# A change to a kernel

A Trainium2 kernel in raw Bass for eight cores. Each change is traced through the code before it is run; then its result is given, and at the end why.

## The inputs

From the reference program:

~~~python
kernel_name = 'mk_sandwich_d1_jaxref_1024_6b115f'
def setup_inputs(seed: int = 0):
    np.random.seed(seed)
    _w = jnp.asarray
    def _L0_attn_setup():
        import jax, jax.numpy as jnp
        import numpy as np
        N_HEADS = 16
        key = jax.random.key(seed)
        k_x, k_q, k_k, k_v, k_o = jax.random.split(key, 5)
        N, S, D = (8, 4096, 1024)
        scale = 0.02
        return {'x': jax.random.normal(k_x, (N, S, D), dtype=jnp.float32), 'Wq': jax.random.normal(k_q, (D, D), dtype=jnp.float32) * scale, 'Wk': jax.random.normal(k_k, (D, D), dtype=jnp.float32) * scale, 'Wv': jax.random.normal(k_v, (D, D), dtype=jnp.float32) * scale, 'Wo': jax.random.normal(k_o, (D, D), dtype=jnp.float32) * scale, 'bo': jnp.zeros((D,), dtype=jnp.float32)}
    _L0_attn_in = _L0_attn_setup()
    def _L0_ffn_setup():
        import jax, jax.numpy as jnp
        import numpy as np
        from jax import lax
        T, B, I, M, O = (256, 64, 1024, 1024, 1024)
        def _xavier(key, shape):
            fan_out, fan_in = shape
            limit = float(np.sqrt(6.0 / (fan_in + fan_out)))
            return jax.random.uniform(key, shape, jnp.float32, -limit, limit)
        key = jax.random.key(seed)
        ks = jax.random.split(key, 9)
        x = jax.random.normal(ks[0], (T, B, I), jnp.float32)
        return {'x': x, 'wf': _xavier(ks[1], (M, I)), 'uf': _xavier(ks[2], (M, M)), 'bf': jnp.zeros((M,), jnp.float32), 'wi': _xavier(ks[3], (M, I)), 'ui': _xavier(ks[4], (M, M)), 'bi': jnp.zeros((M,), jnp.float32), 'wc': _xavier(ks[5], (M, I)), 'uc': _xavier(ks[6], (M, M)), 'bc': jnp.zeros((M,), jnp.float32), 'wo': _xavier(ks[7], (O, I)), 'uo': _xavier(ks[8], (O, M)), 'bo': jnp.zeros((O,), jnp.float32), 'in_c': jnp.zeros((M,), jnp.float32)}
    _L0_ffn_in = _L0_ffn_setup()
    _d = {
        "L0_attn_x": _L0_attn_in["x"],
        "L0_attn_Wq": _L0_attn_in["Wq"],
        "L0_attn_Wk": _L0_attn_in["Wk"],
        "L0_attn_Wv": _L0_attn_in["Wv"],
        "L0_attn_Wo": _L0_attn_in["Wo"],
        "L0_attn_bo": _L0_attn_in["bo"],
        "L0_ffn_wf": _L0_ffn_in["wf"],
        "L0_ffn_uf": _L0_ffn_in["uf"],
        "L0_ffn_bf": _L0_ffn_in["bf"],
        "L0_ffn_wi": _L0_ffn_in["wi"],
        "L0_ffn_ui": _L0_ffn_in["ui"],
        "L0_ffn_bi": _L0_ffn_in["bi"],
        "L0_ffn_wc": _L0_ffn_in["wc"],
        "L0_ffn_uc": _L0_ffn_in["uc"],
        "L0_ffn_bc": _L0_ffn_in["bc"],
        "L0_ffn_wo": _L0_ffn_in["wo"],
        "L0_ffn_uo": _L0_ffn_in["uo"],
        "L0_ffn_bo": _L0_ffn_in["bo"],
        "L0_ffn_in_c": _L0_ffn_in["in_c"],
    }
    _x0 = _d["L0_attn_x"]
    _d["L0_attn_x"] = jax.random.normal(jax.random.fold_in(jax.random.key(seed), 1), (8, 4096, 1024), dtype=_x0.dtype)
    del _x0
    return _d
~~~

## The kernel

This version passes the check below. Parts that the changes do not touch are left out, as marked.

~~~python
import numpy as np
import ml_dtypes
import concourse.bass as bass
import concourse.mybir as mybir
from concourse.bass_utils import run_bass_kernel_spmd
F32 = mybir.dt.float32
BF16 = mybir.dt.bfloat16
AF = mybir.ActivationFunctionType
AL = mybir.AluOpType
AX = mybir.AxisListType.X
D = 1024
NB = 8
NT = 4
NCORES = 8
EPS = 1e-5
NG = 128
FW = ("wf", "uf", "wi", "ui", "wc", "uc", "wo2", "uo2")
def head_groups():
    return ([("V", 0, i % 4, i // 4) for i in range(8)]
            + [("K", 0, i // 2, i % 2) for i in range(8)]
            + [("Q", 0, i // 2, i % 2) for i in range(8)])
def fill(n, i):
    if n == NB - 1:
        return ("F", 0, i // 3, i % 3)
    if n == NB - 2:
        if i < 8:
            return ("V", n + 1, i // 2, i % 2)
        return ("K" if i < 16 else "Q", n + 1, i % 4, i // 4 % 2)
    tt, j = i // 6, i % 6
    if j < 2:
        return ("V", n + 1, tt, j)
    return ("KQ"[tt % 2], n + 1, j - 2, tt // 2)
def slot_groups(G):
    if G >= NG:
        return {128: [("Z", 7, 2, 0), ("Z", 7, 2, 1)],
                130: [("Z", 7, 3, 0), ("Z", 7, 3, 1)]}.get(G, [])
    n, s = G // 16, G % 16
    zt, zh = s // 4, s % 4
    first = zt * 6 + (0, 1, 2, 4)[zh]
    out = [fill(n, i) for i in range(first, first + (1 if zh < 2 else 2))]
    if zh < 2 and (zt >= 2 or n > 0):
        out.append(("Z", n - 1, 2 + zt, zh) if zt < 2 else ("Z", n, zt - 2, zh))
    if n == 6 and s in MV_SLOTS:
        out.append(("M", 0, MV_SLOTS[s], 0))
    return out
MV_SLOTS = {8: 1, 11: 0, 13: 2}
F0_SLOT = {}
for _s in range(16):
    for _k in [k for k in slot_groups(112 + _s) if k[0] == "F" and k[3] == 2]:
        F0_SLOT[_k[2]] = _s
BIG = head_groups() + [k for G in range(NG + 3) for k in slot_groups(G)]
BN = {k: b for b, k in enumerate(BIG)}
ACT_CNT = []
DVE_CNT = []
for _k in BIG:
    ACT_CNT.append((ACT_CNT[-1] if ACT_CNT else 0) + (_k[0] in "VKQF"))
    DVE_CNT.append((DVE_CNT[-1] if DVE_CNT else 0) + (_k[0] in "KQZM"))
def hpos(hq):
    if hq < 16:
        return (hq // 4) * 4 + (hq + 2) % 4
    return hq
def hq_xw(v, half):
    return 4 * v + half if v < 4 else 16 + 2 * (v - 4) + half
def hq_cu(tt, half):
    return 4 * tt + 2 + half
def build():
    nc = bass.Bass("TRN2", target_bir_lowering=False)
    def din(name, shape, dt=F32):
        return nc.dram_tensor(name, shape, dt, kind="ExternalInput").ap()
    def dscr(name, shape, dt):
        return nc.dram_tensor(name, shape, dt, kind="Internal").ap()
# ... lines 72 to 81 left out
    out_d = nc.dram_tensor("out", [32, 128, D], F32, kind="ExternalOutput").ap()
# ... lines 83 to 88 left out
    BASE = 16512
    pos = [BASE]
    def region(size):
        o = pos[0]
        pos[0] += size
        assert pos[0] <= 229368
        return o
    def at(name, shape, dt, off):
        return nc.alloc_sbuf_tensor_at(name, shape, dt, offset=off)
    oWQ, oWK, oWV, oWO = (region(16384) for _ in range(4))
    oQ0, oQ1, oK0, oK1 = (region(16384) for _ in range(4))
    oXZ = region(16384)
    oXLN = region(4096)
    oXT = region(16384)
    oVT = region(16384)
    oP = region(12288)
    oBO = region(4096)
    oXR = region(8192)
    oM = region(1728)
    oEXL = region(2048)
    wq, wk, wv, wo = (at(n, [128, 8192], BF16, o) for n, o in
                      (("wq", oWQ), ("wk", oWK), ("wv", oWV), ("wo", oWO)))
    qst = [at(f"qst{i}", [128, 8192], BF16, o) for i, o in enumerate((oQ0, oQ1))]
    kst = [at(f"kst{i}", [128, 8192], BF16, o) for i, o in enumerate((oK0, oK1))]
    xin = [at(f"xin{i}", [128, D], F32, oXZ + 4096 * i) for i in range(2)]
    zb = [at(f"zb{i}", [128, D], F32, oXZ + 8192 + 4096 * i) for i in range(2)]
    xln = [at(f"xln{i}", [128, D], BF16, oXLN + 2048 * i) for i in range(2)]
    xT = [at(f"xT{i}", [128, 4096], BF16, oXT + 8192 * i) for i in range(2)]
    vtok = [at(f"vtok{i}", [128, D], BF16, oVT + 2048 * i) for i in range(2)]
    vst = [at(f"vst{i}", [128, 16, 128], BF16, oVT + 4096 + 4096 * i) for i in range(3)]
    vhead = [at(f"vhead{i}", [128, D], BF16, oP + 2048 * i) for i in range(4)]
    xhead = [xin[0], xin[1], zb[0], zb[1]]
    p32 = [at(f"p32_{i}", [128, 512], F32, oP + 2048 * i) for i in range(2)]
    pn = [at(f"pn{i}", [128, 512], BF16, oP + 4096 + 1024 * i) for i in range(2)]
    pt = [at(f"pt{i}", [128, 512], BF16, oP + 6144 + 1024 * i) for i in range(2)]
    zT = [at(f"zT{i}", [128, D], BF16, oP + 8192 + 2048 * i) for i in range(2)]
    bo_bc = at("bo_bc", [128, D], F32, oBO)
    ez = at("ez", [128, D], F32, oXR)
    exr = at("exr", [128, D], F32, oXR + 4096)
    exl = at("exl", [128, D], BF16, oEXL)
    xrb = [at(f"xrb{i}", [128, D], F32, oP + 4096 * i) for i in range(2)]
    xln2 = [at(f"xln2_{i}", [128, D], BF16, oP + 8192 + 2048 * i) for i in range(2)]
    xl = ([at(f"xl{i}", [128, D], BF16, oXZ + 2048 * i) for i in range(4)]
          + [xln[0], xln[1], vtok[0], vtok[1]])
    mo = [oM]
    def misc(name, shape, dt):
        n = shape[1] * (4 if dt is F32 else 2)
        o = mo[0]
        mo[0] += (n + 31) // 32 * 32
        assert mo[0] <= oM + 1728
        return at(name, shape, dt, o)
    ident = misc("ident_sb", [128, 128], BF16)
    bvec = [misc(f"bvec{i}", [128, 8], F32) for i in range(4)]
# ... lines 142 to 161 left out
    hmv, hrs, hnm = ([at(f"{nm_}{i}", [128, w], F32, oHM + 96 * j + 32 * i) for i in range(3)]
                     for j, (nm_, w) in enumerate((("hmv", 4), ("hrs", 2), ("hnm", 2))))
    fwt = [at(n, [128, 8192], BF16, o) for n, o in
           zip(FW[:7], (oWV, oK0, oWK, oQ1, oWQ, oK1, oWO))]
    ust = {0: at("ustf", [128, 8192], BF16, oWV), 1: at("usti", [128, 8192], BF16, oWV),
           2: at("ustc", [128, 8192], BF16, oWK)}
    uo2 = [at(f"uo2_{i}", [128, 4096], BF16, o) for i, o in enumerate((oVT + 8192, oP))]
    gat = [[at(f"{n}{i}", [128, 512], F32, o) for n, o in zip(("tf", "ti", "tg"), offs)]
           for i, offs in enumerate(((oXZ, oXZ + 2048, oXZ + 4096), (oXZ + 6144, oXLN, oXLN + 2048)))]
    cst = at("cst", [128, 4096], F32, oQ0)
    cbf = [at("cbf0", [128, 4096], BF16, oVT), at("cbf1", [128, 4096], BF16, oXR)]
    cu = [at(f"cu{i}", [128, D], F32, oQ0 + 4096 * i) for i in range(4)]
    hbuf = [at(f"hbuf{i}", [128, D], F32, o) for i, o in
            enumerate((oXZ, oXZ + 4096, oXLN, oXZ + 8192, oXZ + 12288, oP + 8192))]
    h1 = [at(f"h1_{i}", [128, D], F32, (oK0, oQ1, oK1)[i // 4] + 4096 * (i % 4))
          for i in range(12)]
    hx = {5: at("hx5", [128, 4096], BF16, oWV), 4: at("hx4", [128, 4096], BF16, oWV + 8192),
# ... lines 179 to 181 left out
    def ps(name):
        return nc.alloc_psum_tensor(name, [128, 512], F32)
# ... lines 184 to 186 left out
    psT = nc.alloc_psum_tensor("ps_t", [128, 1024], BF16)
    fbank = [psS[0], psS[1], big[(len(BIG) - 3) % 3], big[(len(BIG) - 2) % 3]]
    hbank = fbank + [psO[0], psO[1]]
    def sem(name):
        return nc.alloc_semaphore(name)
    d_x = [sem(f"d_x{i}") for i in range(2)]
    d_c = sem("d_c")
    d_xh = [sem(f"d_xh{i}") for i in range(4)]
    d_vh = sem("d_vh")
    d_id, d_b = sem("d_id"), sem("d_b")
    d_w = {k: sem(f"d_w{k}") for k in ("V0", "V1", "K0", "K1", "Q0", "Q1", "Z")}
    d_vs = [sem(f"d_vs{i}") for i in range(2)]
    d_vl = [sem(f"d_vl{i}") for i in range(3)]
    d_zs = [sem(f"d_zs{i}") for i in range(2)]
# ... lines 201 to 210 left out
    d_ho = [sem(f"d_ho{i}") for i in range(12)]
    s_ms, s_cst = sem("s_ms"), sem("s_cst")
    s_bs, s_bn, s_rs, s_ap = sem("s_bs"), sem("s_bn"), sem("s_rs"), sem("s_ap")
    s_t1, s_t1e = sem("s_t1"), sem("s_t1e")
    s_big, e_act, e_dve = sem("s_big"), sem("e_act"), sem("e_dve")
# ... lines 216 to 225 left out
    ZLAST = {u: BN[("Z", u // 4, u % 4, 1)] for u in range(32)}
    def tensor(t):
        def group(key):
            kind, n, i, half = key
            b = BN[key]
            bank = big[b % 3]
            if b >= 3:
                if BIG[b - 3][0] in "VKQF":
                    t.wait_ge(e_act, ACT_CNT[b - 3])
                if BIG[b - 3][0] in "KQZM":
                    t.wait_ge(e_dve, DVE_CNT[b - 3])
            if kind == "V":
                if half == 0:
                    t.wait_ge(s_t1e, n * 4 + i + 1)
                if n == 0 and i == 0:
                    t.wait_ge(d_w[f"V{half}"], 16)
                for ft in range(8):
                    mm = t.matmul(bank[:], xT[n % 2][:, ft * 512 + i * 128:ft * 512 + (i + 1) * 128],
                                  wv[:, ft * D + half * 512:ft * D + half * 512 + 512],
                                  start=ft == 0, stop=ft == 7)
            elif kind in "KQ":
                w = wk if kind == "K" else wq
                if i == 0:
                    t.wait_ge(s_t1e, n * 4 + 2 * half + 2)
                if n == 0 and half == 0 and i % 2 == 0:
                    t.wait_ge(d_w[f"{kind}{i // 2}"], 16)
                for e in range(2):
                    c = 2 * i + e
                    for ft in range(8):
                        mm = t.matmul(bank[:, e * 256:(e + 1) * 256],
                                      w[:, ft * D + c * 128:ft * D + (c + 1) * 128],
                                      xT[n % 2][:, ft * 512 + half * 256:ft * 512 + half * 256 + 256],
                                      start=ft == 0, stop=ft == 7)
            elif kind == "F":
                if i == 0:
                    t.wait_ge(d_fw[2 * half], 16)
                    t.wait_ge(p_t2e, 4)
                for ft in range(8):
                    mm = t.matmul(bank[:], fwt[2 * half][:, ft * D + i * 128:ft * D + (i + 1) * 128],
                                  xT[0][:, ft * 512:(ft + 1) * 512], start=ft == 0, stop=ft == 7)
            elif kind == "M":
                t.wait_ge(d_us[i], 16)
                t.wait_ge(s_cst, 1)
                for mt in range(8):
                    for m2 in range(8):
                        mm = t.matmul(bank[:, mt:mt + 1],
                                      ust[i][:, m2 * D + mt * 128:m2 * D + (mt + 1) * 128],
                                      c0b[:, m2:m2 + 1], start=m2 == 0, stop=m2 == 7)
            else:
                u = n * 4 + i
                if half == 0:
                    t.wait_ge(s_oe, 2 * u + 2)
                    if u == 0:
                        t.wait_ge(d_w["Z"], 16)
                for ft in range(8):
                    mm = t.matmul(bank[:], zT[u % 2][:, ft * 128:(ft + 1) * 128],
                                  wo[:, ft * D + half * 512:ft * D + half * 512 + 512],
                                  start=ft == 0, stop=ft == 7)
            mm.then_inc(s_big, 1)
# ... lines 285 to 303 left out
        def values(G):
# ... lines 305 to 311 left out
            for e in range(2):
                a = 2 * uu + e
                for par in range(2):
                    mm = t.matmul(psO[k % 2][:, (a % 4) * 128:(a % 4 + 1) * 128],
                                  vst[u % 3][:, par * 8 + a, :],
                                  pt[G % 2][:, (par * 2 + e) * 128:(par * 2 + e + 1) * 128],
                                  start=par == 0, stop=par == 1)
            mm.then_inc(s_pv, 1)
        def flip1(u):
            t.wait_ge(s_ap, u + 1)
            if u >= 1:
                t.wait_ge(s_t1e, u)
            if u == 0:
                t.wait_ge(d_id, 16)
            for ft in range(8):
                mm = t.transpose(psT[:, ft * 128:(ft + 1) * 128],
                                 xln[u % 2][:, ft * 128:(ft + 1) * 128], ident[:])
            mm.then_inc(s_t1, 1)
        def flip2(u):
            if u < 8:
                t.wait_ge(d_xl[u // 4], 64)
                src = xl[u]
            else:
                t.wait_ge(p_ap, u + 1)
                src = xln2[u % 2]
            if u == 0:
                t.wait_ge(s_t1e, 32)
            else:
                t.wait_ge(p_t2e, u)
            for ft in range(8):
                mm = t.transpose(psT[:, ft * 128:(ft + 1) * 128],
                                 src[:, ft * 128:(ft + 1) * 128], ident[:])
            mm.then_inc(p_t2, 1)
        for u in range(4):
            flip1(u)
        for i, key in enumerate(head_groups()):
            group(key)
            if i in (12, 14, 17, 19):
                flip1(4 + (12, 14, 17, 19).index(i))
        def w_part(n, k):
            q = (n - 1) * 24 + k
            mt, gi = k // 3, k % 3
            if q < 2:
                t.wait_ge(s_exp, NG - 1 + q)
            elif q < 4:
                t.wait_ge(e_dve, DVE_CNT[len(BIG) - 5 + q])
            else:
                t.wait_ge(g_ev, q - 3)
            if k == 0:
                t.wait_ge(p_t2e, 4 * n + 4)
            for ft in range(8):
                t.matmul(fbank[q % 4][:],
                         fwt[2 * gi][:, ft * D + mt * 128:ft * D + (mt + 1) * 128],
                         xT[n % 2][:, ft * 512:(ft + 1) * 512], start=ft == 0, stop=False)
        def u_part(n, k):
            q = (n - 1) * 24 + k
            mt, gi = k // 3, k % 3
            if q < 3:
                t.wait_ge(d_fw[2 * gi + 1], 16)
            for m2 in range(8):
                if k == 0:
                    t.wait_ge(s_cb, 8 * (n - 1) + m2 + 1)
                mm = t.matmul(fbank[q % 4][:],
                              fwt[2 * gi + 1][:, m2 * D + mt * 128:m2 * D + (mt + 1) * 128],
                              cbf[n % 2][:, m2 * 512:(m2 + 1) * 512], start=False, stop=m2 == 7)
            mm.then_inc(s_f, 1)
        for G in range(NG):
# ... lines 379 to 382 left out
            scores(G)
            for key in gs[1:]:
                group(key)
            if G >= 3:
                values(G - 3)
            if n < 6 and s % 4 == 3:
                flip1((n + 2) * 4 + s // 4)
            if n == 6 and s in (2, 5, 8, 11):
                flip2((2, 5, 8, 11).index(s))
            if n == 7 and s in (0, 2, 4, 6):
                flip2(4 + s // 2)
# ... lines 394 to 414 left out
        def h_free(hq):
            if hq < 4:
                t.wait_ge(g_ev, 165 + hq)
            elif hq >= 6:
                t.wait_ge(h_ev, hpos(hq - 6) + 1)
# ... lines 420 to 451 left out
    def vector(v):
        def stats1a(u):
            r = u % 2
            xi = xhead[u % 4] if u < 8 else xin[r]
            if u < 8:
                v.wait_ge(d_xh[u % 4], 16 * (u // 4 + 1))
            else:
                v.wait_ge(d_x[r], 16 * (u // 2 - 3))
            v.bn_stats(bst[r][:, 0:6], xi[:, 0:512])
        def stats1b(u):
            r = u % 2
            xi = xhead[u % 4] if u < 8 else xin[r]
            v.bn_stats(bst[r][:, 6:12], xi[:, 512:1024]).then_inc(s_bs, 1)
            v.wait_ge(s_bs, u + 1)
            v.bn_aggr(mv[r][:], bst[r][:]).then_inc(s_bn, 1)
        def stats1(u):
            stats1a(u)
            stats1b(u)
        def apply1(u):
            r = u % 2
            v.wait_ge(s_rs, u + 1)
            if u >= 2:
                v.wait_ge(s_t1, u - 1)
            xi = xhead[u % 4] if u < 8 else xin[r]
            v.tensor_scalar(xln[r][:], xi[:], mv[r][:, 0:1], rs_[r][:],
                            AL.subtract, AL.mult).then_inc(s_ap, 1)
        def flip1_out(u):
            n, tt = u // 4, u % 4
            v.wait_ge(s_t1, u + 1)
            dst = xT[n % 2][:].rearrange("p (f t) -> p f t", f=8)[:, :, tt * 128:(tt + 1) * 128]
            v.tensor_copy(dst, psT[:].rearrange("p (f t) -> p f t", f=8)).then_inc(s_t1e, 1)
        def evict(key):
            kind, n, i, half = key
            b = BN[key]
            bank = big[b % 3]
            if kind in "VF":
                return
            v.wait_ge(s_big, b + 1)
            if kind == "M":
                if i < 2:
                    v.scalar_tensor_tensor(b0[i][:], bank[:, 0:8], 0.5, hb[i][:],
                                           AL.mult, AL.add).then_inc(e_dve, 1)
                else:
                    v.tensor_tensor(b0[2][:], bank[:, 0:8], bvec[2][:], AL.add).then_inc(e_dve, 1)
                return
            if kind == "Z":
                u = n * 4 + i
                if half == 0 and u >= 2:
                    v.wait_ge(d_zs[u % 2], 16 * (u // 2))
                if u == 0:
                    v.wait_ge(d_b, 16 * 5)
                c = slice(half * 512, half * 512 + 512)
                v.tensor_tensor(zb[u % 2][:, c], bank[:], bo_bc[:, c],
                                AL.add).then_inc(e_dve, 1)
            else:
                st = kst if kind == "K" else qst
                dst = st[n % 2][0:64, :].rearrange("p (t h) -> p t h", h=16)[
                    :, half * 256:(half + 1) * 256, 8 + 2 * i:10 + 2 * i]
                src = bank[64:128, :].rearrange("p (c t) -> p t c", c=2)
                if kind == "K":
                    v.tensor_copy(dst, src).then_inc(e_dve, 1)
                else:
                    v.tensor_scalar(dst, src, 0.125, None, AL.mult).then_inc(e_dve, 1)
        def recip(G):
            v.wait_ge(s_exp, G + 1)
            v.reciprocal(rl[G % 2][:], ls[G % 2][:]).then_inc(s_rc, 1)
        def rowmax(G):
            v.wait_ge(s_s, G + 1)
            v.reduce_max(nm[G % 2][:], psS[G % 2][:].rearrange("p (k c) -> p k c", k=4),
                         axis=AX, negate=True).then_inc(s_rm, 1)
        def ptrans(G):
            v.wait_ge(s_nrm, G + 1)
            if G >= 2:
                v.wait_ge(s_pv, G - 1)
            v.transpose(pt[G % 2][:], pn[G % 2][:]).then_inc(s_tr, 1)
        def post_stats_a(u):
            r = u % 2
            z = ez if u < 8 else zb[r]
            if u < 8:
                v.wait_ge(d_ez, 16 * (u + 1))
            else:
                v.wait_ge(d_lz[r], 32 * (u // 2 - 3))
            v.bn_stats(bst1[r][:, 0:6], z[:, 0:512])
        def post_stats_b(u):
            r = u % 2
            z = ez if u < 8 else zb[r]
            v.bn_stats(bst1[r][:, 6:12], z[:, 512:1024]).then_inc(p_bs1, 1)
            v.wait_ge(p_bs1, u + 1)
            v.bn_aggr(mv1[r][:], bst1[r][:]).then_inc(p_bn1, 1)
        def post_stats(u):
            post_stats_a(u)
            post_stats_b(u)
        def post_x1(u):
            r = u % 2
            v.wait_ge(p_n1, u + 1)
            v.tensor_tensor(xrb[r][:], xrb[r][:], zb[r][:], AL.add).then_inc(p_x1, 1)
        def post_stats2_a(u):
            r = u % 2
            x1 = exr if u < 8 else xrb[r]
            v.wait_ge(p_x1, u + 1)
            v.bn_stats(bst2[r][:, 0:6], x1[:, 0:512])
        def post_stats2_b(u):
            r = u % 2
            x1 = exr if u < 8 else xrb[r]
            v.bn_stats(bst2[r][:, 6:12], x1[:, 512:1024]).then_inc(p_bs2, 1)
            v.wait_ge(p_bs2, u + 1)
            v.bn_aggr(mv2[r][:], bst2[r][:]).then_inc(p_bn2, 1)
        def post_stats2(u):
            post_stats2_a(u)
            post_stats2_b(u)
# ... lines 562 to 574 left out
        def flip2_out(u):
            n, tt = u // 4, u % 4
            v.wait_ge(p_t2, u + 1)
            if tt == 0 and n >= 2:
                v.wait_ge(d_xs[n % 2], 16 * (n // 2))
            dst = xT[n % 2][:].rearrange("p (f t) -> p f t", f=8)[:, :, tt * 128:(tt + 1) * 128]
            v.tensor_copy(dst, psT[:].rearrange("p (f t) -> p f t", f=8)).then_inc(p_t2e, 1)
        def cell(n, mt):
            i = n * 8 + mt
            tf, ti, tg = (x[:] for x in gat[i % 2])
            S_ = cst[:, mt * 512:(mt + 1) * 512]
            if n == 0:
                v.wait_ge(e_act, ACT_CNT[BN[("F", 0, mt, 0)]])
                v.tensor_scalar(tf, tf, 1.0, c02[:, mt:mt + 1],
                                AL.add, AL.mult).then_inc(s_A, 1)
                v.wait_ge(e_act, ACT_CNT[BN[("F", 0, mt, 2)]])
            else:
                v.wait_ge(g_ev, 3 * (i - 8) + 1)
                v.scalar_tensor_tensor(tf, tf, 1.0, S_, AL.add, AL.mult).then_inc(s_A, 1)
                v.wait_ge(g_ev, 3 * (i - 8) + 3)
            v.scalar_tensor_tensor(ti, ti, 1.0, tg, AL.add, AL.mult).then_inc(s_B, 1)
            v.wait_ge(s_A, i + 1)
            v.wait_ge(s_B, i + 1)
            v.scalar_tensor_tensor(S_, tf, 0.5, ti, AL.mult, AL.add).then_inc(s_S, 1)
            if i == 0:
                v.wait_ge(d_ex1, 16 * 8)
                v.wait_ge(d_exl, 16 * 8)
            v.wait_ge(s_S, i + 1)
            v.tensor_scalar(cbf[(n + 1) % 2][:, mt * 512:(mt + 1) * 512], S_, 0.5, None,
                            AL.mult).then_inc(s_cb, 1)
        stats1(0)
        for u in range(4):
            if u < 3:
                stats1(u + 1)
            apply1(u)
            if u >= 1:
                flip1_out(u - 1)
        flip1_out(3)
        for i, key in enumerate(head_groups()):
            evict(key)
            if i in (9, 11, 13, 15):
                stats1(4 + (i - 9) // 2)
                apply1(4 + (i - 9) // 2)
            if i in (12, 14, 17, 19):
                flip1_out(4 + (12, 14, 17, 19).index(i))
        v.wait_ge(d_b, 16 * 5)
        v.tensor_scalar(hb[0][:], bvec[0][:], 0.5, None, AL.mult)
        v.tensor_scalar(hb[1][:], bvec[1][:], 0.5, None, AL.mult)
        v.tensor_copy(c0b[:], bvec[3][:])
        v.tensor_scalar(c02[:], bvec[3][:], 2.0, None, AL.mult).then_inc(s_cst, 1)
        for G in range(NG + 3):
            n, s = G // 16, G % 16
            gs = slot_groups(G)
            if 1 <= G <= NG:
                recip(G - 1)
            if len(gs) > 0:
                evict(gs[0])
            if G < NG:
                rowmax(G)
            if 2 <= G <= NG + 1:
                ptrans(G - 2)
            if G % 4 == 0 and 4 <= G <= 96:
                flip1_out(G // 4 + 7)
            for key in gs[1:]:
                evict(key)
            if n < 6:
                u = G // 4 + 8
                if s % 4 == 0:
                    stats1a(u)
                elif s % 4 == 1:
                    stats1b(u)
                elif s % 4 == 2:
                    apply1(u)
            if 32 <= G <= 96:
                e = (G - 32) // 8
# ... lines 650 to 683 left out
        def h_add(w):
            for half in range(2):
                hq = hq_xw(w, half)
                c = slice(half * 512, half * 512 + 512)
                v.wait_ge(s_h, hq + 1)
                if half == 0 and w >= 6:
                    v.wait_ge(h_po, w - 5)
                v.tensor_tensor(hbuf[w % 6][:, c], hbank[hq % 6][:], cu[w % 4][:, c],
                                AL.add).then_inc(h_ev, 1)
        def h_stats(w):
            r = w % 2
            v.wait_ge(h_th, w + 1)
            if r == 0 and w >= 6:
                v.wait_ge(h_mn, w // 2 - 2)
            v.bn_stats(bst[r][:, 0:6], hbuf[w % 6][:, 0:512])
            v.bn_stats(bst[r][:, 6:12], hbuf[w % 6][:, 512:1024]).then_inc(h_bs, 1)
            v.wait_ge(h_bs, w + 1)
            v.bn_aggr(hmv[w // 2 % 3][:, 2 * r:2 * r + 2], bst[r][:]).then_inc(h_bn, 1)
# ... lines 702 to 715 left out
        h_stats(31)
    def scalar(a):
        def evict(key):
            kind, n, i, half = key
            b = BN[key]
            bank = big[b % 3]
            if kind in "ZM":
                return
            a.wait_ge(s_big, b + 1)
            if kind == "F":
                if i == 0:
                    a.wait_ge(e_dve, DVE_CNT[BN[("M", 0, half, 0)]])
                    a.wait_ge(p_t2, 4)
                elif i == 1:
                    a.wait_ge(p_t2, 6)
                else:
                    a.wait_ge(s_S, i - 1)
                a.activation(gat[i % 2][half][:], bank[:], AF.Tanh, bias=b0[half][:, i:i + 1],
                             scale=0.5 if half < 2 else 1.0).then_inc(e_act, 1)
                return
            if kind == "V":
                u = n * 4 + i
                if half == 0 and u >= 6:
                    a.wait_ge(d_vs[u % 2], 16 * (u // 2 - 2))
                vt = vhead[u] if u < 4 else vtok[u % 2]
                a.copy(vt[:, half * 512:half * 512 + 512], bank[:]).then_inc(e_act, 1)
            else:
                st = kst if kind == "K" else qst
                dst = st[n % 2][0:64, :].rearrange("p (t h) -> p t h", h=16)[
                    :, half * 256:(half + 1) * 256, 2 * i:2 * i + 2]
                a.activation(dst, bank[0:64, :].rearrange("p (c t) -> p t c", c=2), AF.Copy,
                             scale=1.0 if kind == "K" else 0.125).then_inc(e_act, 1)
        def exps(G):
            a.wait_ge(s_rm, G + 1)
            if G == 0:
                a.wait_ge(d_vh, 16 * 4)
            if G >= 2:
                a.wait_ge(s_nrm, G - 1)
            for pk in range(4):
                c = slice(pk * 128, (pk + 1) * 128)
                ex = a.activation(p32[G % 2][:, c], psS[G % 2][:, c], AF.Exp,
                                  bias=nm[G % 2][:, pk:pk + 1],
                                  accum_out=ls[G % 2][:, pk:pk + 1])
            ex.then_inc(s_exp, 1)
        def oevict(k):
            u, half = k // 2, k % 2
            a.wait_ge(s_pv, 2 * k + 2)
            if half == 0 and u >= 2:
                a.wait_ge(s_big, ZLAST[u - 2] + 1)
            dst = zT[u % 2][:].rearrange("p (t a q) -> p a t q", t=8, a=8)[:, half * 4:half * 4 + 4]
            a.copy(dst, psO[k % 2][:].rearrange("p (a t q) -> p a t q", a=4, t=8)).then_inc(s_oe, 1)
        def post_norm(u):
            r = u % 2
            z = ez if u < 8 else zb[r]
            a.wait_ge(p_m1, u + 1)
            a.activation(z[:], z[:], AF.Identity, bias=nmr1[r][:],
                         scale=rs1[r][:]).then_inc(p_n1, 1)
        a.wait_ge(s_mh, 1)
        a.activation(junk[:], mhalf[:, 0:1], AF.Exp)
        for key in head_groups():
            evict(key)
        for G in range(NG + 3):
            n, s = G // 16, G % 16
            gs = slot_groups(G)
            if len(gs) > 0:
                evict(gs[0])
            if G < NG:
                exps(G)
            for key in gs[1:]:
                evict(key)
            if 32 <= G < 96 and G % 8 == 4:
                post_norm((G - 32) // 8)
# ... lines 788 to 806 left out
        def h_apply(w):
            pr, r = w // 2 % 3, w % 2
            a.wait_ge(h_mn, w // 2 + 1)
            a.activation(hbuf[w % 6][:], hbuf[w % 6][:], AF.Identity, bias=hnm[pr][:, r:r + 1],
                         scale=hrs[pr][:, r:r + 1]).then_inc(h_ap, 1)
        for w in range(32):
            a.wait_ge(h_ev, hpos(hq_xw(w, 1)) + 1)
            a.activation(hbuf[w % 6][:], hbuf[w % 6][:], AF.Tanh).then_inc(h_th, 1)
            if w >= 3:
                h_apply(w - 3)
        for w in range(29, 32):
            h_apply(w)
    def gpsimd(g):
        for kind, dst, src in (("V", wv, wv_d), ("K", wk, wk_d), ("Q", wq, wq_d)):
            for c in range(2):
                g.dma_start(out=dst[:].rearrange("p (f m) -> p f m", f=8)[:, :, c * 512:c * 512 + 512],
                            in_=src.rearrange("(f p) m -> p f m", p=128)[:, :, c * 512:c * 512 + 512]
                            ).then_inc(d_w[f"{kind}{c}"], 16)
        g.dma_start(out=wo[:].rearrange("p (f m) -> p f m", f=8),
                    in_=wo_d.rearrange("(f p) m -> p f m", p=128)).then_inc(d_w["Z"], 16)
        g.memset(mhalf[:], -0.5).then_inc(s_mh, 1)
        g.wait_ge(s_mh, 1)
        for i in range(3):
            mem = g.memset(vst[i][:], 0.0)
        mem.then_inc(s_ms, 1)
        def rstd1(u):
            r = u % 2
            g.wait_ge(s_bn, u + 1)
            if u >= 2:
                g.wait_ge(s_ap, u - 1)
            g.tensor_scalar(rs_[r][:], mv[r][:, 1:2], EPS, None, AL.add).then_inc(s_ve, 1)
            g.wait_ge(s_ve, u + 1)
            g.tensor_tensor(rs_[r][:], rs_[r][:], mhalf[:, 0:1], AL.pow).then_inc(s_rs, 1)
        def normp(G):
            g.wait_ge(s_rc, G + 1)
            if G >= 2:
                g.wait_ge(s_tr, G - 1)
            for pk in range(4):
                c = slice(pk * 128, (pk + 1) * 128)
                op = g.tensor_scalar(pn[G % 2][:, c], p32[G % 2][:, c], rl[G % 2][:, pk:pk + 1],
                                     1.0, AL.mult, AL.mult)
            op.then_inc(s_nrm, 1)
        def post_r1(u):
            r = u % 2
            g.wait_ge(p_bn1, u + 1)
            g.tensor_scalar(rs1[r][:], mv1[r][:, 1:2], EPS, None, AL.add).then_inc(p_ve1, 1)
            g.wait_ge(p_ve1, u + 1)
            g.tensor_tensor(rs1[r][:], rs1[r][:], mhalf[:, 0:1], AL.pow).then_inc(p_r1, 1)
            g.wait_ge(p_r1, u + 1)
            g.tensor_scalar(nmr1[r][:], mv1[r][:, 0:1], rs1[r][:], -1.0,
                            AL.mult, AL.mult).then_inc(p_m1, 1)
        def post_r2(u):
            r = u % 2
            g.wait_ge(p_bn2, u + 1)
            g.tensor_scalar(rs2[r][:], mv2[r][:, 1:2], EPS, None, AL.add).then_inc(p_ve2, 1)
            g.wait_ge(p_ve2, u + 1)
            g.tensor_tensor(rs2[r][:], rs2[r][:], mhalf[:, 0:1], AL.pow).then_inc(p_r2, 1)
        def precast(i):
            w, q = i // 4, i % 4
            g.dma_start(out=fw_scr[w].rearrange("p (f m) -> p f m", f=8)[:, 2 * q:2 * q + 2, :],
                        in_=fw_d[w].rearrange("(f p) m -> p f m", p=128)[:, 2 * q:2 * q + 2, :]
                        ).then_inc(d_pre[w], 16)
        for u in range(8):
            rstd1(u)
        for G in range(NG + 3):
            n, s = G // 16, G % 16
            if 1 <= G <= NG:
                normp(G - 1)
            if n < 6 and s % 4 == 2:
                rstd1((n + 2) * 4 + s // 4)
            if 32 <= G <= 96:
                e = (G - 32) // 8
                if G % 8 == 4:
                    post_r1(e)
                elif G % 8 == 5:
                    g.wait_ge(p_n1, e + 1)
                    g.wait_ge(d_exr, 16 * (e + 1))
                    g.tensor_tensor(exr[:], exr[:], ez[:], AL.add).then_inc(p_x1, 1)
                elif G % 8 == 0 and e > 0:
                    post_r2(e - 1)
            if G < 96 and G % 3 == 1:
                precast(G // 3)
        for u in range(8, 32):
            post_r1(u)
            post_r2(u)
        def h_rstd(p):
            m = hmv[p % 3][:].rearrange("p (t c) -> p c t", c=2)
            g.wait_ge(h_bn, 2 * p + 2)
            if p >= 3:
                g.wait_ge(h_ap, 2 * (p - 3) + 2)
            g.tensor_scalar(hrs[p % 3][:], m[:, 1, :], EPS, None, AL.add).then_inc(h_ve, 1)
            g.wait_ge(h_ve, p + 1)
            g.tensor_tensor(hrs[p % 3][:], hrs[p % 3][:], mhalf[:], AL.pow).then_inc(h_r, 1)
            g.wait_ge(h_r, p + 1)
            g.tensor_tensor(hnm[p % 3][:], m[:, 0, :], hrs[p % 3][:], AL.mult).then_inc(h_m, 1)
            g.wait_ge(h_m, p + 1)
            g.tensor_scalar(hnm[p % 3][:], hnm[p % 3][:], -1.0, None, AL.mult).then_inc(h_mn, 1)
        def h_out(w):
            g.wait_ge(h_ap, w + 1)
            g.wait_ge(d_h1[w % 12], 16 * (w // 12 + 1))
            g.tensor_tensor(h1[w % 12][:], h1[w % 12][:], hbuf[w % 6][:], AL.add).then_inc(h_po, 1)
        for w in range(36):
            if w % 2 == 0 and 2 <= w <= 32:
                h_rstd(w // 2 - 1)
            if w >= 4:
                h_out(w - 4)
    def sync(s):
        def xload(u):
            s.wait_ge(s_ap, u - 1)
            s.dma_start(out=xin[u % 2][:], in_=x_d[u]).then_inc(d_x[u % 2], 16)
        def xload_head(u):
            if u >= 4:
                s.wait_ge(s_ap, u - 3)
            s.dma_start(out=xhead[u % 4][:], in_=x_d[u]).then_inc(d_xh[u % 4], 16)
        def vstore(u):
            s.wait_ge(e_act, ACT_CNT[BN[("V", u // 4, u % 4, 1)]])
            if u < 4:
                s.dma_start(out=v_scr[u], in_=vhead[u][:]).then_inc(d_vh, 16)
            else:
                s.dma_start(out=v_scr[u], in_=vtok[u % 2][:]).then_inc(d_vs[u % 2], 16)
        def vload(u):
            if u < 4:
                s.wait_ge(d_vh, 16 * 4)
            else:
                s.wait_ge(d_vs[u % 2], 16 * (u // 2 - 1))
            if u < 3:
                s.wait_ge(s_ms, 1)
            else:
                s.wait_ge(s_pv, 4 * (u - 3) + 4)
            for par in range(2):
                src = bass.AP(tensor=v_scr.tensor, offset=u * 131072 + par * 65536,
                              ap=[[64, 128], [8192, 8], [1, 64]])
                s.dma_start(out=vst[u % 3][:, par * 8:par * 8 + 8, par * 64:par * 64 + 64],
                            in_=src).then_inc(d_vl[u % 3], 16)
        def zstore(u):
            s.wait_ge(e_dve, DVE_CNT[ZLAST[u]])
            s.dma_start(out=z_scr[u], in_=zb[u % 2][:]).then_inc(d_zs[u % 2], 16)
        def fload(w):
            s.wait_ge(d_pre[w], 64)
            s.dma_start(out=fwt[w][:], in_=fw_scr[w]).then_inc(d_fw[w], 16)
        def early_z_load(u):
            s.wait_ge(d_zs[u % 2], 16 * (u // 2 + 1))
            if u >= 1:
                s.wait_ge(p_x1, u)
            s.dma_start(out=ez[:], in_=z_scr[u]).then_inc(d_ez, 16)
        def early_xr_load(u):
            if u >= 1:
                s.wait_ge(d_ex1, 16 * u)
                s.wait_ge(p_ap, u)
            s.dma_start(out=exr[:], in_=xr_d[u]).then_inc(d_exr, 16)
        def early_x1_store(u):
            s.wait_ge(p_x1, u + 1)
            s.dma_start(out=x1_scr[u], in_=exr[:]).then_inc(d_ex1, 16)
        def early_xl_store(u):
            s.wait_ge(p_ap, u + 1)
            s.dma_start(out=xl_scr[u], in_=exl[:]).then_inc(d_exl, 16)
        def xl_load(u):
            s.wait_ge(d_exl, 16 * (4 if u < 4 else 8))
            s.dma_start(out=xl[u][:], in_=xl_scr[u]).then_inc(d_xl[u // 4], 16)
        def u_stage(i):
            s.wait_ge(d_pre[2 * i + 1], 64)
            s.dma_start(out=ust[i][:], in_=fw_scr[2 * i + 1]).then_inc(d_us[i], 16)
# ... lines 969 to 971 left out
                s.wait_ge(d_zs[r], 16 * 16)
            else:
                s.wait_ge(p_x1, u - 1)
            s.dma_start(out=zb[r][:], in_=z_scr[u]).then_inc(d_lz[r], 16)
            if u < 10:
                s.wait_ge(s_pv, NG)
            else:
                s.wait_ge(d_x1[r], 16 * (u // 2 - 4))
                s.wait_ge(p_ap, u - 1)
            s.dma_start(out=xrb[r][:], in_=xr_d[u]).then_inc(d_lz[r], 16)
        def post_store(u):
            s.wait_ge(p_x1, u + 1)
            s.dma_start(out=x1_scr[u], in_=xrb[u % 2][:]).then_inc(d_x1[u % 2], 16)
        def xs_store(n):
            s.wait_ge(p_t2e, 4 * n + 4)
            s.dma_start(out=xs_scr[n], in_=xT[n % 2][:]).then_inc(d_xs[n % 2], 16)
        s.dma_start(out=ident[:], in_=id_d).then_inc(d_id, 16)
        for u in range(8):
            xload_head(u)
        for i in range(2):
            s.dma_start(out=qst[i][64:72, :], in_=mq_d).then_inc(d_c, 16)
            s.dma_start(out=kst[i][64:72, :], in_=mk_d).then_inc(d_c, 16)
        for u in range(4):
            vstore(u)
        for u in range(3):
            vload(u)
        for i in range(4):
            s.dma_start(out=bvec[i][:], in_=bias_d[i]).then_inc(d_b, 16)
        s.dma_start(out=bo_bc[:], in_=bass.AP(tensor=bo_d.tensor, offset=0,
                                              ap=[[0, 128], [1, D]])).then_inc(d_b, 16)
        for u in range(8, 10):
            xload(u)
        for G in range(NG + 3):
            n, sl = G // 16, G % 16
            if (G + 5) % 4 == 0 and 3 <= (G + 5) // 4 < 32:
                vload((G + 5) // 4)
            if 30 <= G <= 97:
                e = (G - 32) // 8
                if G % 8 == 6:
                    if e >= 0:
                        early_x1_store(e)
                    if e < 7:
                        early_z_load(e + 1)
                elif G % 8 == 1:
                    if e > 0:
                        early_xl_store(e - 1)
                    if e < 8:
                        early_xr_load(e)
            if n < 6 and sl % 4 == 1:
                vstore((n + 1) * 4 + sl // 4)
            elif n == 6 and sl in (1, 2, 3, 5):
                vstore(28 + (1, 2, 3, 5).index(sl))
            for key in slot_groups(G):
                if key[0] == "Z" and key[3] == 1:
                    zstore(key[1] * 4 + key[2])
            if n < 6 and sl % 4 == 2 and G // 4 + 10 < 32:
                xload(G // 4 + 10)
            if n == 6:
                if sl == 0:
                    s.wait_ge(s_ap, 32)
                    for u in range(4):
                        xl_load(u)
                elif sl == 6:
                    s.wait_ge(s_big, BN[("V", 7, 3, 1)] + 1)
                    u_stage(1)
                elif sl == 7:
                    s.wait_ge(s_t1, 32)
                    s.wait_ge(d_vs[0], 16 * 14)
                    s.wait_ge(d_vs[1], 16 * 14)
                    for u in range(4, 8):
                        xl_load(u)
                elif sl == 9:
                    s.wait_ge(s_big, BN[("M", 0, 1, 0)] + 1)
                    u_stage(0)
                elif sl == 11:
                    s.wait_ge(s_big, BN[("K", 7, 3, 1)] + 1)
                    u_stage(2)
                elif sl == 12:
                    s.wait_ge(s_big, BN[("M", 0, 0, 0)] + 1)
                    fload(0)
                elif sl == 14:
                    s.wait_ge(s_big, BN[("M", 0, 2, 0)] + 1)
                    fload(2)
            elif n == 7:
                if sl == 0:
                    s.wait_ge(s_big, BN[("Q", 7, 3, 1)] + 1)
                    fload(4)
                    s.wait_ge(s_s, 112)
                    fload(1)
                elif sl == 1:
                    xs_store(0)
                elif sl == 9:
                    xs_store(1)
                elif sl == 15:
                    s.wait_ge(s_s, NG)
                    fload(3)
# ... lines 1068 to 1086 left out
        def h1_load(w):
            n, tt = 7 - w // 4, w % 4
            if w >= 12:
                s.wait_ge(d_ho[w % 12], 16 * (w // 12))
            else:
                s.wait_ge(d_x1[(n * 4 + tt) % 2], 16 * 12)
            s.dma_start(out=h1[w % 12][:], in_=x1_scr[n * 4 + tt]).then_inc(d_h1[w % 12], 16)
        def hx_load(n):
            s.wait_ge(d_xs[n % 2], 16 * 3)
            s.dma_start(out=hx[n][:], in_=xs_scr[n]).then_inc(d_hx[n], 16)
# ... lines 1097 to 1116 left out
    with nc.allow_low_precision("bf16 matmul operands and attention weights; "
                                "fp32 accumulation, state and layer norms"):
        with nc.Block() as block:
# ... lines 1120 to 1123 left out
            block.sync(sync)
    return nc
_CACHE = {}
HEADS = np.concatenate([np.arange(0, 16, 2), np.arange(1, 16, 2)])
def _rows_for_core(j):
    tt, a, q = np.meshgrid(np.arange(4), np.arange(8), HEADS, indexing="ij")
    return (256 * q + 32 * j + 8 * tt + a).reshape(-1)
def kernel(L0_attn_x, L0_attn_Wq, L0_attn_Wk, L0_attn_Wv, L0_attn_Wo,
           L0_attn_bo, L0_ffn_wf, L0_ffn_uf, L0_ffn_bf, L0_ffn_wi, L0_ffn_ui,
# ... lines 1133 to 1136 left out
    TT = lambda a: np.ascontiguousarray(np.asarray(a, f32).T)
# ... lines 1138 to 1164 left out
    for j in range(NCORES):
        out[:, _rows_for_core(j), :] = res.results[j]["out"].reshape(NB, 512, D)
    return out
~~~

## The check

Each version is built for the chip and then run in the instruction-level simulator with its race detector on. The run must end, and the outputs must be finite and agree with the reference within bounds. A version can fail by a data race, a semaphore race, a deadlock, NaN or inf, wrong values, a read of memory that it has not written, or a refusal by the build. The simulator fills memory that was never written with NaN and refuses most reads of bytes that still belong to an earlier tile. The race detector takes semaphore waits and drains, with what follows from them, as order. Queue order serves between TensorE's matmuls and transposes, except in the row-tile case below; on another engine it does not order a compute instruction's write after an earlier compute instruction's read, whatever the distance. It also counts as data races, when nothing orders them, two engines on one PSUM bank and 32-partition quadrant, reads included; two matmuls from different row tiles of one tiling mode into one bank and quadrant; and two Pool instructions in which different Q7 cores both read or both write the same 16 partitions, the cores being counted from each operand's start partition. A wait on an engine's compute instruction covers its earlier compute instructions. Most reads of SBUF or PSUM bytes last written under another tensor's name are refused, padding included.

## Change 1, to the kernel above

~~~diff
--- before.py
+++ after.py
@@ -16,7 +16,7 @@
 NG = 128
 FW = ("wf", "uf", "wi", "ui", "wc", "uc", "wo2", "uo2")
 def head_groups():
-    return ([("V", 0, i % 4, i // 4) for i in range(8)]
+    return ([("V", i // 4 % 2, i % 4, i // 8) for i in range(16)]
             + [("K", 0, i // 2, i % 2) for i in range(8)]
             + [("Q", 0, i // 2, i % 2) for i in range(8)])
 def fill(n, i):
@@ -36,8 +36,11 @@
                 130: [("Z", 7, 3, 0), ("Z", 7, 3, 1)]}.get(G, [])
     n, s = G // 16, G % 16
     zt, zh = s // 4, s % 4
-    first = zt * 6 + (0, 1, 2, 4)[zh]
-    out = [fill(n, i) for i in range(first, first + (1 if zh < 2 else 2))]
+    if n == 0:
+        out = [("KQ"[zt % 2], 1, zh, zt // 2)]
+    else:
+        first = zt * 6 + (0, 1, 2, 4)[zh]
+        out = [fill(n, i) for i in range(first, first + (1 if zh < 2 else 2))]
     if zh < 2 and (zt >= 2 or n > 0):
         out.append(("Z", n - 1, 2 + zt, zh) if zt < 2 else ("Z", n, zt - 2, zh))
     if n == 6 and s in MV_SLOTS:
@@ -116,7 +119,8 @@
     xT = [at(f"xT{i}", [128, 4096], BF16, oXT + 8192 * i) for i in range(2)]
     vtok = [at(f"vtok{i}", [128, D], BF16, oVT + 2048 * i) for i in range(2)]
     vst = [at(f"vst{i}", [128, 16, 128], BF16, oVT + 4096 + 4096 * i) for i in range(3)]
-    vhead = [at(f"vhead{i}", [128, D], BF16, oP + 2048 * i) for i in range(4)]
+    vhead = [at(f"vhead{i}", [128, D], BF16, (oP, oXR)[i // 4] + 2048 * (i % 4))
+             for i in range(8)]
     xhead = [xin[0], xin[1], zb[0], zb[1]]
     p32 = [at(f"p32_{i}", [128, 512], F32, oP + 2048 * i) for i in range(2)]
     pn = [at(f"pn{i}", [128, 512], BF16, oP + 4096 + 1024 * i) for i in range(2)]
@@ -342,12 +346,11 @@
                 mm = t.transpose(psT[:, ft * 128:(ft + 1) * 128],
                                  src[:, ft * 128:(ft + 1) * 128], ident[:])
             mm.then_inc(p_t2, 1)
-        for u in range(4):
-            flip1(u)
+        flip1(0)
         for i, key in enumerate(head_groups()):
+            if i < 7:
+                flip1(i + 1)
             group(key)
-            if i in (12, 14, 17, 19):
-                flip1(4 + (12, 14, 17, 19).index(i))
         def w_part(n, k):
             q = (n - 1) * 24 + k
             mt, gi = k // 3, k % 3
@@ -603,25 +606,20 @@
             v.tensor_scalar(cbf[(n + 1) % 2][:, mt * 512:(mt + 1) * 512], S_, 0.5, None,
                             AL.mult).then_inc(s_cb, 1)
         stats1(0)
-        for u in range(4):
-            if u < 3:
+        for u in range(8):
+            if u < 7:
                 stats1(u + 1)
             apply1(u)
             if u >= 1:
                 flip1_out(u - 1)
-        flip1_out(3)
-        for i, key in enumerate(head_groups()):
-            evict(key)
-            if i in (9, 11, 13, 15):
-                stats1(4 + (i - 9) // 2)
-                apply1(4 + (i - 9) // 2)
-            if i in (12, 14, 17, 19):
-                flip1_out(4 + (12, 14, 17, 19).index(i))
+        flip1_out(7)
         v.wait_ge(d_b, 16 * 5)
         v.tensor_scalar(hb[0][:], bvec[0][:], 0.5, None, AL.mult)
         v.tensor_scalar(hb[1][:], bvec[1][:], 0.5, None, AL.mult)
         v.tensor_copy(c0b[:], bvec[3][:])
         v.tensor_scalar(c02[:], bvec[3][:], 2.0, None, AL.mult).then_inc(s_cst, 1)
+        for key in head_groups():
+            evict(key)
         for G in range(NG + 3):
             n, s = G // 16, G % 16
             gs = slot_groups(G)
@@ -735,9 +733,9 @@
                 return
             if kind == "V":
                 u = n * 4 + i
-                if half == 0 and u >= 6:
-                    a.wait_ge(d_vs[u % 2], 16 * (u // 2 - 2))
-                vt = vhead[u] if u < 4 else vtok[u % 2]
+                if half == 0 and u >= 10:
+                    a.wait_ge(d_vs[u % 2], 16 * (u // 2 - 4))
+                vt = vhead[u] if u < 8 else vtok[u % 2]
                 a.copy(vt[:, half * 512:half * 512 + 512], bank[:]).then_inc(e_act, 1)
             else:
                 st = kst if kind == "K" else qst
@@ -748,7 +746,7 @@
         def exps(G):
             a.wait_ge(s_rm, G + 1)
             if G == 0:
-                a.wait_ge(d_vh, 16 * 4)
+                a.wait_ge(d_vh, 16 * 8)
             if G >= 2:
                 a.wait_ge(s_nrm, G - 1)
             for pk in range(4):
@@ -826,9 +824,6 @@
                     in_=wo_d.rearrange("(f p) m -> p f m", p=128)).then_inc(d_w["Z"], 16)
         g.memset(mhalf[:], -0.5).then_inc(s_mh, 1)
         g.wait_ge(s_mh, 1)
-        for i in range(3):
-            mem = g.memset(vst[i][:], 0.0)
-        mem.then_inc(s_ms, 1)
         def rstd1(u):
             r = u % 2
             g.wait_ge(s_bn, u + 1)
@@ -868,6 +863,9 @@
                         ).then_inc(d_pre[w], 16)
         for u in range(8):
             rstd1(u)
+        for i in range(3):
+            mem = g.memset(vst[i][:], 0.0)
+        mem.then_inc(s_ms, 1)
         for G in range(NG + 3):
             n, s = G // 16, G % 16
             if 1 <= G <= NG:
@@ -920,15 +918,15 @@
             s.dma_start(out=xhead[u % 4][:], in_=x_d[u]).then_inc(d_xh[u % 4], 16)
         def vstore(u):
             s.wait_ge(e_act, ACT_CNT[BN[("V", u // 4, u % 4, 1)]])
-            if u < 4:
+            if u < 8:
                 s.dma_start(out=v_scr[u], in_=vhead[u][:]).then_inc(d_vh, 16)
             else:
                 s.dma_start(out=v_scr[u], in_=vtok[u % 2][:]).then_inc(d_vs[u % 2], 16)
         def vload(u):
-            if u < 4:
-                s.wait_ge(d_vh, 16 * 4)
-            else:
-                s.wait_ge(d_vs[u % 2], 16 * (u // 2 - 1))
+            if u < 8:
+                s.wait_ge(d_vh, 16 * 8)
+            else:
+                s.wait_ge(d_vs[u % 2], 16 * (u // 2 - 3))
             if u < 3:
                 s.wait_ge(s_ms, 1)
             else:
@@ -991,14 +989,14 @@
         for i in range(2):
             s.dma_start(out=qst[i][64:72, :], in_=mq_d).then_inc(d_c, 16)
             s.dma_start(out=kst[i][64:72, :], in_=mk_d).then_inc(d_c, 16)
-        for u in range(4):
-            vstore(u)
-        for u in range(3):
-            vload(u)
         for i in range(4):
             s.dma_start(out=bvec[i][:], in_=bias_d[i]).then_inc(d_b, 16)
         s.dma_start(out=bo_bc[:], in_=bass.AP(tensor=bo_d.tensor, offset=0,
                                               ap=[[0, 128], [1, D]])).then_inc(d_b, 16)
+        for u in range(8):
+            vstore(u)
+        for u in range(3):
+            vload(u)
         for u in range(8, 10):
             xload(u)
         for G in range(NG + 3):
@@ -1017,7 +1015,7 @@
                         early_xl_store(e - 1)
                     if e < 8:
                         early_xr_load(e)
-            if n < 6 and sl % 4 == 1:
+            if 0 < n < 6 and sl % 4 == 1:
                 vstore((n + 1) * 4 + sl // 4)
             elif n == 6 and sl in (1, 2, 3, 5):
                 vstore(28 + (1, 2, 3, 5).index(sl))
@@ -1036,8 +1034,8 @@
                     u_stage(1)
                 elif sl == 7:
                     s.wait_ge(s_t1, 32)
-                    s.wait_ge(d_vs[0], 16 * 14)
-                    s.wait_ge(d_vs[1], 16 * 14)
+                    s.wait_ge(d_vs[0], 16 * 12)
+                    s.wait_ge(d_vs[1], 16 * 12)
                     for u in range(4, 8):
                         xl_load(u)
                 elif sl == 9:
~~~

### Trace

1. Hunks in order.
- `head_groups` has 16 V keys (blocks 0 and 1), then the K and Q keys of block 0.
- `slot_groups` for n == 0 gives one K or Q key of block 1 per slot. Z keys are appended as before.
- `vhead` has eight tiles, four at `oP` and four at `oXR`.
- PE issues `flip1(i + 1)` before `group` for i < 7.
- DVE does stats, apply and flip-out for u = 0..7, then the bias work (`s_cst`), then the head evictions.
- ACT uses `vhead` for u < 8 and a `d_vs` count shifted by two. `exps(0)` waits for `d_vh` at 128.
- Pool moves the `vst` memsets (`s_ms`) behind the eight `rstd1` calls.
- SP changes: `vstore`/`vload` counts, bias loads ahead of the V stores, no `vstore` in block 0, and 16*12 at sl 7.

2. Key census. Head i = 0..3 is V(0,tt,0), 4..7 is V(1,tt,0), 8..11 is V(0,tt,1), 12..15 is V(1,tt,1). Block 0 slots give K half 0 (s 0..3), Q half 0 (4..7), K half 1 (8..11) and Q half 1 (12..15), with i = zh. That is all 16 keys once. Head plus non-Z keys were 24+24 and are now 32+16, both 48. Z keys keep their slots, so from G = 16 on every `BN`, `ACT_CNT` and `DVE_CNT` value is as before. `len(BIG)` is equal, so `fbank` names the same banks.

3. Can the PE head stall for ever? PE runs flip1(0), flip1(1), group 0, flip1(2), group 1 and so on. `flip1(u)` waits for `s_ap` u+1 and `s_t1e` u. Group i < 8 waits for `s_t1e` i+1. DVE trip u runs stats(u+1), apply(u), flip_out(u-1).
- Trip 2: apply(2) needs `s_t1` 1, which is flip1(0).
- Trip 3: apply(3) needs `s_t1` 2. flip1(1) needs `s_t1e` 1, from flip_out(0) in trip 1.
- Trip 7: apply(7) needs `s_t1` 6. flip1(5) sits before group 4, behind group 3, which needs `s_t1e` 4 from flip_out(3) in trip 4.
- Group 3 also waits for ACT to evict group 0, and that wait is free of DVE.

Final flip_out(7) needs flip1(7), which sits before group 6 behind group 5 and needs `s_t1e` 7 from trip 7. No cycle.

4. Input tiles. stats(4) in trip 3 waits `d_xh[0]` at 32. `xload_head(4)` needs `s_ap` 1, from trip 0. stats(7) in trip 6 needs `s_ap` 4, from trip 3. Each reload follows the apply that last read the slot.

5. DVE reuse of its small tiles, where queue order does not order a write after a read. For mv[r]: apply(u-1) reads it, then stats(u+1) issues bn_stats with `s_bs`, waits for u+2, and only then runs bn_aggr. The wait covers the earlier apply. For bst[r]: aggr(u-1) precedes the bn_stats of u, and the `s_bs` wait of u+1 covers it before stats(u+1) writes. Pool's read of mv precedes `s_rs`, which apply waited for. `rs_` is rewritten by Pool only after `s_ap` u-1. xln[r] is rewritten after `s_t1` u-1, the flip of u-2.

6. DVE evicts nothing until flip_out(7) and the bias work. Which PE group needs DVE first? Group 19 waits for the eviction of K at b = 16. Groups 16..18 wait only for ACT's V evictions. DVE's intervening `d_b` wait of 80 needs five DMAs, now issued by SP before `vstore(0)`. In front of them SP waits only for `s_ap` up to 4. So SP reaches them before it waits for any V group.

7. SP then waits `e_act` for V(0,0,1), count 9, up to V(1,3,1), count 16. Those depend on PE and ACT only. Eight stores each add 16 to `d_vh`; both consumers wait for the full 128, so partial completions of several transfers cannot satisfy them. `vload(0)` next needs `s_ms`. Pool posts it after rstd1(7), whose waits, `s_bn` 8 and `s_ap` 6, come from the DVE head loop. The last memset's increment covers the earlier two, and nothing reads or writes `vst` before it.

8. Does `vhead[4..7]` at `oXR` meet `ez` or `exr`? 4*2048 fills exactly 8192 bytes. ez is first loaded at G = 30 and exr at G = 33, both by SP after its `d_vh` 128 wait, so ACT's writes and the stores' reads are over. Each load fills a 4096-byte row under its own name before use. `vhead[0..3]` meets p32, pn and pt. ACT waits for `d_vh` 128 before p32, and pn and pt follow through `s_exp`, `s_rc`, `s_nrm`. zT starts at oP+8192, beyond them.

9. `vtok` counts. First user is u = 8, with no predecessor on that slot. u = 10 waits 16*(5-4) = 16, the store of 8. u = 31 waits 16*11, the store of 29. `vload(8)` waits 16*(4-3) = 16, and u = 31 waits 16*12. Even u from 8 to 30 are 12 stores, matching the 16*12 at sl 7. Stores on one semaphore do not overlap, because the next write of vtok waits for the previous store.

10. Are all `vstore` calls still issued once? Head 0..7, n = 1..5 gives 8..27, n = 6 gives 28..31. `vload(3)` at G = 7 to `vload(7)` at G = 23 use `d_vh`. `vload(8)` at G = 27 follows `vstore(8)` at G = 17.

11. xT reuse. xT[1] holds block 1 for all of G < 16; it is next written by flip_out(12) at G = 20, after `s_t1` 13. PE issues flip1(12) at G = 19, behind every block-1 group. xT[0] is rewritten by flip_out(8) at G = 4, after flip1(8) at PE slot 3, behind all head groups. K(1,0,0) waits `s_t1e` 6 and half 1 waits 8; both are already met.

12. `zb` doubles as xhead[2], xhead[3]. DVE writes zb[0] at G = 8, and xload(8) writes only xin[0]. apply(6) and apply(7) read these tiles; flip_out(7)'s wait on `s_t1` 8 follows flip1(7), which waited `s_ap` 8. The DVE write is ordered by that chain. xload(8) and (9) wait `s_ap` 7 and 8, past apply(4) and apply(5).

13. Block 0 slots. PE at G = 8 does K, scores, Z(0,0,0). Z needs `s_oe` 2, thus `s_pv` 4, from values(3) at PE slot 6. Bank waits of b-3 fall in earlier slots or in ones already evicted there. G = 16 starts with b-3 in block 0's last slots. ACT and DVE share K and Q banks on different quadrants.

14. kst[1] and qst[1] have no earlier reader when block 0 fills them. Q(1,3,0) comes at slot 7 and Q(1,3,1) at slot 15, so half 1 is complete no later than before. The waits that order `scores` behind these evictions are left out; the printed code looks counts up through `BN`. In the head, the last Q key moved from b 23 to b 31, and only an unseen fixed number would miss that.

15. `s_cst` is posted earlier, before the K evictions. Its inputs follow `d_b` 80, and its readers M and cell are in block 6 or later. No printed line overwrites hb, c0b or c02 between.

16. Weighing: no cycle, miscount or overlap was found in printed lines. The riskiest new access is vhead[4..7] on the bytes of ez and exr, closed by `s.wait_ge(d_vh, 16 * 8)` in `vload` ahead of both loads on SP. The remaining doubt is the hidden scores wait and any hidden `d_vs` total. The forecast is a pass.

Verdict before the run: it passes the check (chance of passing: 87 in 100).

### Result

The version passed the check. It also gave the right result on a Trainium2 chip.

## Why change 1 passed

A near version failed with a data race:

~~~text
RaceCondition: Single-core race (core 0)
WRITE(vhead4_68) without proper synchronization with prior op WRITE(kst1_50) that updates d_c to 64, but this WRITE only waited on d_c >= 0. The prior op is SDMA packets on HWDGE queue of SP (qSPDynamicHW) engines 0,1,2,3,4,5,6,7 (#12 on engine 0).
Prior Instruction I-16571 :  SP DMACopy out=[dt.bfloat16@kst1_50_set+524288:[[8192, 8], [1, 8192]]] in=[dt.bfloat16@maskk_set:[[8192, 8], [1, 8192]]] queue=qSPDynamicHW mode=Copy oob_is_err=True cce_op=AluOpType.bypass single_packet=False ant_dge_precooked=True  update:S[d_c]+=16
[cut]
~~~

From that version to this one:

~~~diff
--- before.py
+++ after.py
@@ -120,5 +120,5 @@
     vtok = [at(f"vtok{i}", [128, D], BF16, oVT + 2048 * i) for i in range(2)]
     vst = [at(f"vst{i}", [128, 16, 128], BF16, oVT + 4096 + 4096 * i) for i in range(3)]
-    vhead = [at(f"vhead{i}", [128, D], BF16, (oP, oK1)[i // 4] + 2048 * (i % 4))
+    vhead = [at(f"vhead{i}", [128, D], BF16, (oP, oXR)[i // 4] + 2048 * (i % 4))
              for i in range(8)]
     xhead = [xin[0], xin[1], zb[0], zb[1]]
@@ -508,6 +508,4 @@
                                 AL.add).then_inc(e_dve, 1)
             else:
-                if kind == "K" and n == 1 and i == 0 and half == 0:
-                    v.wait_ge(d_vh, 16 * 8)
                 st = kst if kind == "K" else qst
                 dst = st[n % 2][0:64, :].rearrange("p (t h) -> p t h", h=16)[
@@ -741,6 +739,4 @@
                 a.copy(vt[:, half * 512:half * 512 + 512], bank[:]).then_inc(e_act, 1)
             else:
-                if kind == "K" and n == 1 and i == 0 and half == 0:
-                    a.wait_ge(d_vh, 16 * 8)
                 st = kst if kind == "K" else qst
                 dst = st[n % 2][0:64, :].rearrange("p (t h) -> p t h", h=16)[
@@ -750,4 +746,6 @@
         def exps(G):
             a.wait_ge(s_rm, G + 1)
+            if G == 0:
+                a.wait_ge(d_vh, 16 * 8)
             if G >= 2:
                 a.wait_ge(s_nrm, G - 1)
~~~

The easiest place to break is the home of the four new staging tiles. `vhead[4..7]` need 4 × 2048 = 8192 bytes that hold nothing live while the head runs. `oXR` is `region(8192)`. Its printed early tenants are `ez` and `exr`, first loaded by SP at G = 30 and G = 33, after `s.wait_ge(d_vh, 16 * 8)` in `vload`. That wait follows all eight stores, and each store follows its ACT copies.

The near version put the tiles at `oK1`, under `kst[1]`. The message names exactly that pair: the write of `vhead4_68` against the SP DMA of the mask into `kst1_50`, start element 524288 = 64 × 8192, so partitions 64 to 71. ACT had waited on `d_c >= 0`, while the DMA raises `d_c` to 64. Among the writes of `kst[1]`, the waits `d_vh` 128 before the first K eviction of block 1, on DVE and ACT, ordered only the later writes of rows 0 to 63. They did nothing for the mask rows, which `vhead` also covers. With the mask already landed, the copies would overwrite it (likely; not run).

Moving the base to `oXR` removes the overlap. The ACT wait moves to `exps(0)`, where it guards `p32` over `vhead[0..1]`. The deciding rule, that unordered writes to the same bytes race, comes from the message and the stated check.

The trace in hindsight. The forecast was right. Step 8 decided it: it places `vhead[4..7]` in exactly 8192 bytes and closes `ez` and `exr` with the `d_vh` 128 wait.

Two statements are false as written.
- Step 6: "Groups 16..18 wait only for ACT's V evictions". Group 16 also waits for `s_t1e` 2 and `d_w["K0"]`, and group 17 for `s_t1e` 4.
- Step 7: "Those depend on PE and ACT only". The V groups also wait for DVE's `s_t1e`, up to 8, and for `d_w["V0"]` and `d_w["V1"]`.

Neither makes a cycle: the flips finish before DVE's `d_b` wait. Step 3's "that wait is free of DVE" holds only for ACT's own waits: group 0, which ACT evicts, itself waits for DVE's `s_t1e` 1, from flip_out(0) in trip 1, so no cycle follows there either.

Steps 14 and 16 left the `scores` wait and hidden `d_vs` totals open; the pass settles that they do not break this version.

To carry over. When staging tiles are laid over a resident buffer, list every writer of that buffer on all partitions, including one-time constant rows such as the mask in `kst[1]`, and check that each is ordered with the staging writes and not destroyed by them.
